# A change to a kernel

A Trainium2 kernel in Tile for eight cores. Each change is traced through the code before it is run; then its result is given, and at the end why.

## The inputs

From the reference program:

~~~python
kernel_name = 'mk_flamingo_gated_d1_seqx_r4_0c01fd'
~~~

The reference program's inputs, by name, type and shape, before any split over the cores:

~~~text
x: bfloat16 [16, 128, 256]
ctx_1024: bfloat16 [16, 128, 256]
g_xattn: bfloat16 [1]
g_ffn: bfloat16 [1]
L0_xattn_igate_w: bfloat16 [8, 768]
L0_xattn_igate_b: bfloat16 [8]
L0_xattn_fgate_w: bfloat16 [8, 768]
L0_xattn_fgate_b: bfloat16 [8]
L0_xattn_norm_w: bfloat16 [256]
L0_ffn_rw1: bfloat16 [256, 1024]
L0_ffn_rb1: bfloat16 [1024]
L0_ffn_rw2: bfloat16 [1024, 8]
L0_ffn_rb2: bfloat16 [8]
L0_ffn_ew1: bfloat16 [8, 256, 1024]
L0_ffn_eb1: bfloat16 [8, 1024]
L0_ffn_ew2: bfloat16 [8, 1024, 256]
L0_ffn_eb2: bfloat16 [8, 256]
~~~

## The kernel

This version passes the check below.

~~~python
import contextlib
import concourse.bass as bass
from concourse import mybir
from concourse.kernels.custom_comms.operand import get_peer_info
from concourse.libnrt import PhysicalAddress, logical_to_physical_core_id
F32 = mybir.dt.float32
BF16 = mybir.dt.bfloat16
F16 = mybir.dt.float16
I32 = mybir.dt.int32
U32 = mybir.dt.uint32
ALU = mybir.AluOpType
ACTF = mybir.ActivationFunctionType
AX = mybir.AxisListType
ENG = mybir.EngineType
CORES = ("core_a", "core_b", "hbm")
P = 128
NS = 520
ST = 104
NST = NS // ST
CAP = 1024.0
G = 40
def input_shard_spec():
    return {
        "x": (CORES, None, None),
        "ctx_1024": (CORES, None, None),
    }
def core(arm, logical):
    return PhysicalAddress.from_phys(logical_to_physical_core_id(logical, arm.node_id_4), node_id=arm.node_id_4)
def kernel(tc, ins, outs):
    nc = tc.nc
    out = outs[0]
    pid = nc.vector.partition_id()
    with (
        tc.sbuf_pool(name="const", bufs=1) as cp,
        tc.sbuf_pool(name="work", bufs=1) as wp,
        tc.sbuf_pool(name="hbuf", bufs=3) as hp,
        tc.psum_pool(name="psA", bufs=4) as pA,
        contextlib.ExitStack() as stack,
        tc.manual_schedule(engines={ENG.PE, ENG.Activation, ENG.DVE, ENG.Pool}),
    ):
        def bank(shape, dt=F32, name="pa"):
            return pA.tile(shape, dt, tag="a", name=name)
        xs = wp.tile([P, 2, 256], BF16, name="xs")
        cs = wp.tile([P, 2, 256], BF16, name="cs")
        nc.sync.dma_start(out=xs[:], in_=ins["x"].rearrange("b s c -> s b c"))
        nc.scalar.dma_start(out=cs[:], in_=ins["ctx_1024"].rearrange("b s c -> s b c"))
        gw = wp.tile([8, 2, 768], BF16, name="gw")
        nc.sync.dma_start(out=gw[:, 0, :], in_=ins["L0_xattn_igate_w"][:, :])
        nc.scalar.dma_start(out=gw[:, 1, :], in_=ins["L0_xattn_fgate_w"][:, :])
        brow = wp.tile([1, 160], BF16, name="brow")
        nc.vector.memset(brow[:], 0.0)
        wz = cp.tile([P, 512], BF16, name="wz")
        nc.vector.memset(wz[:], 0.0)
        ones = cp.tile([P, 256], BF16, name="ones")
        nc.vector.memset(ones[:], 1.0)
        nc.sync.dma_start(out=brow[0:1, 32:40], in_=ins["L0_xattn_igate_b"][:].unsqueeze(0))
        nc.scalar.dma_start(out=brow[0:1, 96:104], in_=ins["L0_xattn_fgate_b"][:].unsqueeze(0))
        nc.scalar.preload_act_table_set("natural_log_exp_and_others")
        eps = cp.tile([P, 1], F32, name="eps")
        nc.vector.memset(eps[:], 1e-5)
        one1 = cp.tile([P, 1], F32, name="one1")
        nc.vector.memset(one1[:], 1.0)
        epb = cp.tile([P, 1], F32, name="epb")
        nc.vector.memset(epb[:], 1e-6 * 1e-5 ** 0.5)
        onesf = cp.tile([P, P], F32, name="onesf")
        nc.vector.memset(onesf[:], 1.0)
        wT = wp.tile([P, 6, 160], BF16, name="wT")
        nc.vector.memset(wT[:], 0.0)
        ahl = wp.tile([P, P], BF16, name="ahl")
        nc.vector.memset(ahl[:], 0.0)
        mhl = wp.tile([P, P], BF16, name="mhl")
        nc.vector.memset(mhl[:], 0.0)
        rw1 = wp.tile([P, 2, 1024], BF16, name="rw1")
        nwg = wp.tile([P, 258], BF16, name="nwg")
        brows = wp.tile([P, P], BF16, name="brows")
        nc.vector.memset(brows[64:P, :], 0.0)
        rb2 = wp.tile([1, 8], BF16, name="rb2")
        rw2 = wp.tile([P, 8, 8], BF16, name="rw2")
        eb2 = wp.tile([8, 256], BF16, name="eb2")
        w1 = [wp.tile([P, 2, 1024], BF16, name=f"w1_{e}") for e in range(8)]
        w2 = [wp.tile([P, 8, 256], BF16, name=f"w2_{e}") for e in range(8)]
        def load_w(e):
            nc.sync.dma_start(out=w1[e][:], in_=ins["L0_ffn_ew1"][e].rearrange("(k p) h -> p k h", p=P))
            nc.sync.dma_start(out=w2[e][:], in_=ins["L0_ffn_ew2"][e].rearrange("(k p) c -> p k c", p=P))
        nc.sync.dma_start(out=rw1[:], in_=ins["L0_ffn_rw1"].rearrange("(k p) h -> p k h", p=P))
        nc.sync.dma_start(out=nwg[:, 256:257], in_=ins["g_xattn"][:].partition_broadcast(P))
        nc.sync.dma_start(out=nwg[:, 257:258], in_=ins["g_ffn"][:].partition_broadcast(P))
        nc.sync.dma_start(out=nwg[:, 0:256], in_=ins["L0_xattn_norm_w"][:].partition_broadcast(P))
        nc.sync.dma_start(out=brows[64:72, :], in_=ins["L0_ffn_rb1"][:].rearrange("(k p) -> k p", p=P))
        nc.sync.dma_start(out=brows[0:64, :], in_=ins["L0_ffn_eb1"].rearrange("e (k p) -> (e k) p", p=P))
        nc.sync.dma_start(out=rw2[:], in_=ins["L0_ffn_rw2"].rearrange("(k p) e -> p k e", p=P))
        load_w(0)
        nc.sync.dma_start(out=rb2[:], in_=ins["L0_ffn_rb2"][:].unsqueeze(0))
        nc.sync.dma_start(out=eb2[:], in_=ins["L0_ffn_eb2"][:, :])
        for e in range(1, 8):
            load_w(e)
        call = wp.tile([8, 8], BF16, name="call")
        every = [wp.tile([P, 8, 256], BF16, name=f"every{b}") for b in range(2)]
        cc = stack.enter_context(
            tc.collective(replica_groups=[list(range(8))], shared_outs=[call[:], every[0][:], every[1][:]], sems=3)
        )
        d0 = cp.tile([P, P], F32, name="d0")
        nc.gpsimd.iota(d0[:], [[1, P]], base=0, channel_multiplier=-1, allow_small_or_imprecise_dtypes=True)
        ident = cp.tile([P, P], BF16, name="ident")
        nc.vector.tensor_scalar(ident[:], d0[:], 0.0, None, ALU.is_equal)
        selv = cp.tile([P, 16], F32, name="selv")
        nc.gpsimd.iota(selv[:], [[-32, 2], [-1, 8]], base=0, channel_multiplier=1, allow_small_or_imprecise_dtypes=True)
        sel0 = cp.tile([P, 16], F32, name="sel0")
        nc.gpsimd.tensor_scalar(sel0[:], selv[:], 0.0, None, ALU.is_equal)
        sels = cp.tile([P, 16], F32, name="sels")
        nc.gpsimd.tensor_scalar(sels[:], selv[:], 64.0, None, ALU.is_equal)
        nc.gpsimd.tensor_tensor(sels[:], sels[:], sel0[:], ALU.add)
        sel = cp.tile([P, 16, P], BF16, name="sel")
        nc.gpsimd.tensor_copy(out=sel[:], in_=sels[:].unsqueeze(2).broadcast_to([P, 16, P]))
        sel5 = sel[:].rearrange("p (b c j) s -> p b c j s", b=2, c=2)
        vau = wp.tile([P, 2, 8, 33], BF16, name="vau")
        nc.gpsimd.memset(vau[:, :, :, 32:33], 1.0)
        vs = wp.tile([P, 2, 8], F32, name="vs")
        iota8 = cp.tile([P, 8], F32, name="iota8")
        nc.gpsimd.iota(iota8[:], [[1, 8]], base=0, channel_multiplier=0, allow_small_or_imprecise_dtypes=True)
        iota1 = cp.tile([P, 256], F16, name="iota1")
        nc.gpsimd.iota(iota1[:], [[1, 256]], base=1, channel_multiplier=0, allow_small_or_imprecise_dtypes=True)
        iotas = cp.tile([P, NS], F16, name="iotas")
        nc.gpsimd.iota(iotas[:], [[1, NS]], base=0, channel_multiplier=0, allow_small_or_imprecise_dtypes=True)
        tri = cp.tile([8, 8], F32, name="tri")
        nc.gpsimd.iota(tri[:], [[1, 8]], base=0, channel_multiplier=-1, allow_small_or_imprecise_dtypes=True)
        nc.gpsimd.tensor_scalar(tri[:], tri[:], 0.0, None, ALU.is_gt)
        trb = cp.tile([8, P], BF16, name="trb")
        slot = cp.tile([P, NST], F32, name="slot")
        nc.gpsimd.iota(slot[:], [[ST, NST]], base=0, channel_multiplier=1, allow_small_or_imprecise_dtypes=True)
        slot7 = cp.tile([P, 2], F32, name="slot7")
        nc.gpsimd.iota(slot7[:], [[P, 2]], base=0, channel_multiplier=1, allow_small_or_imprecise_dtypes=True)
        identf = cp.tile([P, P], F32, name="identf")
        nc.gpsimd.tensor_scalar(identf[:], d0[:], 0.0, None, ALU.is_equal)
        upper = cp.tile([P, P], BF16, name="upper")
        nc.gpsimd.tensor_scalar(upper[:], d0[:], 0.0, None, ALU.is_gt)
        mask = cp.tile([P, P], BF16, name="mask")
        st = {}
        def ln_stats(src, b, nm):
            if nm not in st:
                st[nm] = (
                    wp.tile([P, 2, 6], F32, name=f"st{nm}"),
                    wp.tile([P, 2, 2], F32, name=f"mv{nm}"),
                    wp.tile([P, 2], F32, name=f"rs{nm}"),
                )
            s_, mv, _ = st[nm]
            nc.vector.bn_stats(out=s_[:, b, :], in_=src[:, b, :])
            nc.vector.bn_aggr(out=mv[:, b, :], in_=s_[:, b, :])
        def ln_rstd(nm, bs=slice(0, 2)):
            _, mv, rs = st[nm]
            nc.scalar.activation(rs[:, bs], mv[:, bs, 1], ACTF.Ln, bias=eps[:])
            nc.scalar.activation(rs[:, bs], rs[:, bs], ACTF.Exp, scale=-0.5)
        def ln_apply(src, dst, b, nm, eng):
            _, mv, rs = st[nm]
            eng.tensor_scalar(dst[:, b, :], src[:, b, :], mv[:, b, 0:1], rs[:, b:b + 1], ALU.subtract, ALU.mult)
        with tc.psum_pool(name="psE", bufs=3) as pE, tc.psum_pool(name="psW", bufs=1) as pW:
            def small(shape, dt=F32, name="pe"):
                return pE.tile(shape, dt, tag="e", name=name)
            pwm = pW.tile([P, 512], F32, name="pwm")
            gates_ = []
            def warm(n, gate=None):
                for _ in range(n):
                    if gate is None:
                        nc.tensor.matmul(pwm[:], wz[:, 0:P], wz[:], start=True, stop=True)
                    else:
                        nc.tensor.matmul(pwm[0:1, :], gate[:], wz[:], start=True, stop=True)
            def gate():
                t = wp.tile([P, 1], BF16, name=f"gt{len(gates_)}")
                gates_.append(t)
                nc.vector.memset(t[:], 0.0)
                return t
            def tp(src, b, name):
                pt = small([P, 2, P], BF16, name=name)
                for c in range(2):
                    nc.tensor.transpose(pt[:, c, :], src[:, b, c * P:(c + 1) * P], ident[:])
                return pt
            cT = wp.tile([P, 2, 256], BF16, name="cT")
            qT = wp.tile([P, 2, 256], BF16, name="qT")
            q = wp.tile([P, 2, 256], BF16, name="q")
            xT = wp.tile([P, 2, 256], BF16, name="xT")
            warm(5)
            for b in range(2):
                ln_stats(xs, b, "1")
            ln_rstd("1")
            nc.vector.tensor_scalar(mask[:], d0[:], 0.0, -30000.0, ALU.is_lt, ALU.mult)
            for b in range(2):
                pt = tp(cs, b, "ptc")
                nc.vector.tensor_copy(out=cT[:, :, b * P:(b + 1) * P], in_=pt[:])
            pw = small([P, 6, 2, 8], BF16, name="pw")
            for j in range(6):
                for i in range(2):
                    nc.tensor.transpose(pw[:, j, i, :], gw[:, i, j * P:(j + 1) * P], ident[0:8, 0:8])
            nc.scalar.copy(wT[:, :, 32:160].rearrange("p j (g x) -> p j g x", x=64)[:, :, :, 0:8], pw[:])
            warm(3)
            pls = []
            def mask_mm():
                pl = bank([P, 2, 2, P], name="pl")
                nc.tensor.matmul(
                    pl[:].rearrange("p b c s -> p (b c) s"), ident[:],
                    mask[:].unsqueeze(1).broadcast_to([P, 4, P]), start=True, stop=False, skip_group_check=True,
                )
                pls.append(pl)
            mask_mm()
            for b in range(2):
                ln_apply(xs, q, b, "1", nc.vector)
            for b in range(2):
                pt = tp(q, b, "ptq")
                if b:
                    nc.scalar.copy(qT[:, :, b * P:(b + 1) * P], pt[:])
                else:
                    nc.vector.tensor_copy(out=qT[:, :, b * P:(b + 1) * P], in_=pt[:])
            for b in range(2):
                c3 = cs[:, b, :].rearrange("p (h d) -> p h d", d=32)
                nc.vector.tensor_reduce(vs[:, b, :], c3, AX.X, ALU.add)
            vw = wp.tile([P, 2, 8, 32], BF16, name="vw")
            nwt3 = nwg[:, 0:256].rearrange("p (h d) -> p h d", d=32)
            for b in range(2):
                c3 = cs[:, b, :].rearrange("p (h d) -> p h d", d=32)
                nc.vector.scalar_tensor_tensor(
                    vau[:, b, :, 0:32], vs[:, b, :].unsqueeze(2).broadcast_to([P, 8, 32]), -1.0 / 32, c3, ALU.mult, ALU.add
                )
                nc.gpsimd.tensor_tensor(vw[:, b], vau[:, b, :, 0:32], nwt3, ALU.mult)
            pg = small([P, P], name="pg")
            lst = [(brow[0:1, 32:160], ones[0:1, 0:P]), (brow[0:1, 0:P], ones[0:1, 0:P])]
            for j in (2, 3, 4, 5, 0, 1):
                for b in range(2):
                    lo = 32 - 32 * b
                    src = qT if j < 2 else cT
                    lst.append((wT[:, j, lo:lo + P], src[:, j % 2, b * P:(b + 1) * P]))
            for i, (l, r) in enumerate(lst):
                nc.tensor.matmul(pg[:], l, r, start=(i == 0), stop=(i == len(lst) - 1))
            fz = wp.tile([G, P], F32, name="fz")
            ab = wp.tile([G, P], F32, name="ab")
            ig = wp.tile([G, P], F32, name="ig")
            nc.scalar.activation(ab[:], pg[64:64 + G, :], ACTF.Abs)
            nc.scalar.activation(ab[:], ab[:], ACTF.Exp, scale=-1.0)
            nc.scalar.activation(ab[:], ab[:], ACTF.Ln, bias=one1[0:G, :])
            nc.vector.tensor_scalar(fz[:], pg[64:64 + G, :], 0.0, None, ALU.min)
            nc.vector.tensor_copy(out=ig[:], in_=pg[0:G, :])
            qk = []
            for j in range(4):
                pq = small([P, 2, 2, P], name="pq")
                for b in range(2):
                    for c in range(2):
                        nc.tensor.matmul(
                            pq[:, b, c, :],
                            cT[32 * j:32 * j + 32, c, b * P:(b + 1) * P],
                            qT[32 * j:32 * j + 32, c, b * P:(b + 1) * P],
                            start=True, stop=True,
                        )
                qs = wp.tile([P, 512], BF16, name=f"qk{j}")
                nc.scalar.activation(
                    qs[:], pq[:].rearrange("p b c s -> p (b c s)"), ACTF.Copy, scale=32.0 ** -0.5
                )
                qk.append(qs)
                if j < 3:
                    mask_mm()
            pb_ = small([P, 72], BF16, name="pbias")
            nc.tensor.transpose(pb_[:], brows[0:72, :], ident[0:72, 0:72])
            bcol = wp.tile([P, 72], F32, name="bcol")
            tg = wp.tile([P, 2], F32, name="tg")
            nc.scalar.activation(tg[:], nwg[:, 256:258], ACTF.Exp, scale=-2.0)
            lf = wp.tile([G, P], F32, name="lf")
            nc.vector.tensor_tensor(lf[:], fz[:], ab[:], ALU.subtract)
            F = wp.tile([G, P], F32, name="F")
            nc.vector.tensor_tensor_scan(F[:], onesf[0:G, :], lf[:], 0.0, ALU.mult, ALU.add)
            a = wp.tile([G, P], F32, name="a")
            nc.vector.tensor_tensor(a[:], ig[:], F[:], ALU.subtract)
            M = wp.tile([G, P], F32, name="M")
            nc.vector.tensor_tensor_scan(M[:], a[:], a[:], -3.0e38, ALU.max, ALU.max)
            nc.gpsimd.tensor_copy(out=ahl[0:G, :], in_=a[:])
            nc.gpsimd.tensor_tensor(ahl[64:64 + G, :], a[:], ahl[0:G, :], ALU.subtract)
            nc.vector.tensor_scalar(mhl[0:G, :], M[:], -1.0, None, ALU.mult)
            nc.vector.scalar_tensor_tensor(mhl[64:64 + G, :], M[:], -1.0, mhl[0:G, :], ALU.mult, ALU.subtract)
            mxd = wp.tile([G, P], F32, name="mxd")
            nc.vector.tensor_tensor(mxd[:], F[:], M[:], ALU.add)
            nc.vector.tensor_copy(out=bcol[:], in_=pb_[:])
            nc.gpsimd.tensor_scalar(tg[:], tg[:], 1.0, None, ALU.add)
            nc.vector.reciprocal(tg[:], tg[:])
            nc.gpsimd.tensor_scalar(tg[:], tg[:], 2.0, -1.0, ALU.mult, ALU.add)
            nc.vector.tensor_copy(out=trb[:], in_=tri[:, bass.ds(pid, 1)].broadcast_to([8, P]))
            for b in range(2):
                nc.gpsimd.memset(every[b][:], 0.0)
            eT7 = wp.tile([P, 2, 256], BF16, name="eT7")
            nc.gpsimd.memset(eT7[:], 0.0)
            eS = []
            for i in range(3):
                eS.append(wp.tile([P, 2, 256], BF16, name=f"eS{i}"))
                nc.gpsimd.memset(eS[i][:], 0.0)
            base = wp.tile([P, 9], F32, name="base")
            nc.gpsimd.memset(base[:, 0:1], 0.0)
            CT = []
            D = []
            for j in range(4):
                nc.tensor.matmul(pls[j][:], ahl[:], sel5[:, :, :, j, :], start=False, stop=False, skip_group_check=True)
                for b in range(2):
                    for c in range(2):
                        nc.tensor.matmul(
                            pls[j][:, b, c, :], sel5[:, b, c, j, :], mhl[:], start=False, stop=True, skip_group_check=True
                        )
                d = wp.tile([P, 512], BF16, name=f"D{j}")
                nc.scalar.activation(d[:], pls[j][:].rearrange("p b c s -> p (b c s)"), ACTF.Exp)
                D.append(d)
            for j in range(4):
                C = wp.tile([P, 2, 2, P], BF16, name=f"C{j}")
                nc.vector.tensor_tensor(C[:].rearrange("p b c s -> p (b c s)"), qk[j][:], D[j][:], ALU.mult)
                CT.append(C)
            pmx = small([P, G], name="pmx")
            nc.tensor.transpose(pmx[:], mxd[:], identf[0:G, 0:G])
            nx = wp.tile([P, 2, 8], F32, name="nx")
            for b in range(2):
                nc.scalar.activation(nx[:, b, :], pmx[:, 32 * b:32 * b + 8], ACTF.Exp, scale=-1.0)
            pcw = [bank([P, 8, 32], name="pcw") for b in range(2)]
            cv = [small([P, 8, 33], name="pc") for b in range(2)]
            for h in (0, 4, 1, 5, 2, 6, 3, 7):
                for b in range(2):
                    nc.tensor.matmul(cv[b][:, h, :], CT[h % 4][:, b, h // 4, :], vau[:, b, h, :], start=True, stop=True)
                    nc.tensor.matmul(pcw[b][:, h, :], CT[h % 4][:, b, h // 4, :], vw[:, b, h, :], start=True, stop=True)
            warm(7)
            nrm = wp.tile([P, 2, 8], F32, name="nrm")
            n2 = wp.tile([P, 2, 8], F32, name="n2")
            cw = wp.tile([P, 2, 8, 32], F32, name="cw")
            sq = wp.tile([P, 2, 8, 32], F32, name="sq")
            vr = wp.tile([P, 2, 8], F32, name="vr")
            x1 = wp.tile([P, 2, 256], F32, name="x1")
            xn = wp.tile([P, 2, 256], BF16, name="xn")
            def normalizer(b):
                nc.vector.scalar_tensor_tensor(nrm[:, b, :], cv[b][:, :, 32], -1.0, nx[:, b, :], ALU.mult, ALU.max)
                nc.vector.tensor_tensor(nrm[:, b, :], cv[b][:, :, 32], nrm[:, b, :], ALU.max)
            nc.scalar.activation(sq[:, 1], cv[1][:, :, 0:32], ACTF.Square)
            normalizer(0)
            nc.scalar.activation(sq[:, 0], cv[0][:, :, 0:32], ACTF.Square)
            normalizer(1)
            nc.scalar.activation(n2[:], nrm[:], ACTF.Square, bias=epb[:], scale=1e-5 ** 0.5)
            nc.scalar.activation(cw[:, 1], pcw[1][:], ACTF.Copy, scale=tg[:, 0:1])
            for b in (1, 0):
                nc.vector.tensor_reduce(vr[:, b, :], sq[:, b], AX.X, ALU.add)
            nc.vector.scalar_tensor_tensor(vr[:], vr[:], 1.0 / 32, n2[:], ALU.mult, ALU.add)
            nc.scalar.activation(vr[:], vr[:], ACTF.Ln)
            nc.scalar.activation(vr[:], vr[:], ACTF.Exp, scale=-0.5)
            warm(6, gate())
            nc.gpsimd.tensor_tensor(cw[:, 1], cw[:, 1], vr[:, 1, :].unsqueeze(2).broadcast_to([P, 8, 32]), ALU.mult)
            nc.gpsimd.tensor_tensor(x1[:, 1, :], cw[:, 1].rearrange("p h d -> p (h d)"), xs[:, 1, :], ALU.add)
            nc.vector.tensor_tensor(cw[:, 0], pcw[0][:], vr[:, 0, :].unsqueeze(2).broadcast_to([P, 8, 32]), ALU.mult)
            nc.vector.scalar_tensor_tensor(
                x1[:, 0, :], cw[:, 0].rearrange("p h d -> p (h d)"), tg[:, 0:1], xs[:, 0, :], ALU.mult, ALU.add
            )
            ln_stats(x1, 0, "2")
            ln_rstd("2", slice(0, 1))
            warm(4, gate())
            ln_stats(x1, 1, "2")
            ln_rstd("2", slice(1, 2))
            ln_apply(x1, xn, 0, "2", nc.vector)
            ln_apply(x1, xn, 1, "2", nc.vector)
            for b in range(2):
                pt = tp(xn, b, "ptx")
                if b:
                    nc.vector.tensor_copy(out=xT[:, :, b * P:(b + 1) * P], in_=pt[:])
                else:
                    nc.scalar.copy(xT[:, :, b * P:(b + 1) * P], pt[:])
            xh = wp.tile([P, 2, 256], BF16, name="xh")
            nc.gpsimd.tensor_copy(out=xh[:, 0, :], in_=x1[:, 1, :])
            nc.gpsimd.tensor_tensor(xh[:, 1, :], x1[:, 1, :], xh[:, 0, :], ALU.subtract)
            hr = wp.tile([P, 8, 256], BF16, name="hr")
            plg = [small([P, 8], name="plg") for b in range(2)]
            for b in range(2):
                nc.tensor.matmul(plg[b][:], ones[0:1, 0:P], rb2[:], start=True, stop=False)
            def logit(m):
                for b in range(2):
                    nc.tensor.matmul(plg[b][:], hr[:, m, b * P:(b + 1) * P], rw2[:, m, :], start=False, stop=(m == 7))
            for m in range(8):
                pr = bank([P, 256], name="pr")
                for k in range(2):
                    nc.tensor.matmul(pr[:], rw1[:, k, m * P:(m + 1) * P], xT[:, k, :], start=(k == 0), stop=(k == 1))
                if m % 2:
                    nc.vector.tensor_scalar(hr[:, m, :], pr[:], bcol[:, 64 + m:65 + m], 0.0, ALU.add, ALU.max)
                else:
                    nc.scalar.activation(hr[:, m, :], pr[:], ACTF.Relu, bias=bcol[:, 64 + m:65 + m])
                if m >= 4:
                    logit(m - 4)
            for m in range(4, 8):
                logit(m)
            warm(4)
            v8 = wp.tile([P, 2, 8], F32, name="v8")
            ix = wp.tile([P, 2, 8], U32, name="ix")
            for b in range(2):
                nc.vector.max(v8[:, b, :], plg[b][:])
            for b in range(2):
                nc.vector.max_index(ix[:, b, :], v8[:, b, :], plg[b][:])
            oh = wp.tile([P, 2, 2, 8], BF16, name="oh")
            nc.vector.tensor_tensor(
                oh[:],
                ix[:, :, 0:2].unsqueeze(3).broadcast_to([P, 2, 2, 8]),
                iota8[:].unsqueeze(1).unsqueeze(1).broadcast_to([P, 2, 2, 8]),
                ALU.is_equal,
            )
            mk = wp.tile([P, 2, 8], BF16, name="mk")
            nc.vector.tensor_tensor(mk[:], oh[:, :, 0, :], oh[:, :, 1, :], ALU.add)
            ppos = small([P, 3, 8], name="ppos")
            nc.tensor.matmul(ppos[:, 2, :], ones[:, 0:P], mk[:, 0, :], start=True, stop=False)
            nc.tensor.matmul(ppos[:, 2, :], ones[:, 0:P], mk[:, 1, :], start=False, stop=True)
            nc.tensor.matmul(ppos[:, 0, :], upper[:], mk[:, 0, :], start=True, stop=True)
            nc.tensor.matmul(ppos[:, 1, :], ones[:, 0:P], mk[:, 0, :], start=True, stop=False)
            nc.tensor.matmul(ppos[:, 1, :], upper[:], mk[:, 1, :], start=False, stop=True)
            meta = wp.tile([1, 8], I32, name="meta")
            nc.vector.tensor_scalar(meta[0:1, 0:8], ppos[0:1, 2, :], 1.0, None, ALU.max)
            posm = wp.tile([P, 2, 8], F32, name="posm")
            nc.vector.scalar_tensor_tensor(posm[:], ppos[:, 0:2, :], 1.0, mk[:], ALU.add, ALU.mult)
            cntm = wp.tile([1, 8], BF16, name="cntm")
            nc.vector.tensor_copy(out=cntm[:], in_=ppos[0:1, 2, :])
            nn = wp.tile([P, 8], F32, name="nn")
            nc.vector.tensor_scalar(nn[:], ppos[:, 2, :], 1.0, None, ALU.max)
        inc_n = cc.remote_dma_broadcast_einops(call[:], cntm[:], remote_sem=cc.sems[2], repeat="R p f -> S (R p) f")
        with (
            tc.psum_pool(name="psX", bufs=2, reuse_waits="tile") as pX,
            tc.psum_pool(name="psO", bufs=1, reuse_waits="tile") as pO,
        ):
            poT = []
            for i in range(2):
                t = pO.tile([P, 2, 256], F32, name=f"po{i}")
                nc.tensor.matmul(t[:].rearrange("p c n -> p (c n)"), wz[:, 0:P], wz[:], start=True, stop=True)
                poT.append(t)
            def mkPe(e):
                Pe = hp.tile([P, 2, 256], BF16, name="Pe", tag="Pe")
                for b in range(2):
                    nc.vector.tensor_scalar(Pe[:, b, :], iota1[:], posm[:, b, e:e + 1], None, ALU.is_equal)
                return Pe
            Pes = {0: mkPe(0)}
            reason = "counts of 256 tokens per expert, made above"
            _, ns = nc.values_load_multi_w_load_instructions(
                meta[0:1, 0:8], engines=[ENG.PE, ENG.Activation, ENG.DVE, ENG.Pool], min_val=1, max_val=256,
                skip_runtime_bounds_check_because=reason,
            )
            rT = [nc.tensor.shape_register(e) for e in range(8)]
            rA = [nc.scalar.shape_register(e) for e in range(8)]
            rB = [nc.scalar.shape_register(8 + e) for e in range(8)]
            rV = [nc.vector.shape_register(e) for e in range(8)]
            rW = {e: nc.vector.shape_register(8 + e) for e in (2, 5)}
            for g4 in range(2):
                es = range(4 * g4, 4 * g4 + 4)
                nc.tensor.move_shape([rT[e] for e in es], [[(1, ns[e])] for e in es])
                nc.scalar.move_shape([rA[e] for e in es], [[(1, ns[e]), (256, 2)] for e in es])
                nc.scalar.move_shape([rB[e] for e in es], [[(1, ns[e])] for e in es])
                nc.vector.move_shape([rV[e] for e in es], [[(1, ns[e])] for e in es])
            offs = [0]
            for e in range(6):
                offs.append(nc.s_assert_within(
                    offs[-1] + ns[e], 0, 512 + e, skip_runtime_bounds_check_because="the counts add up to 512 or less"
                ))
            eT = wp.tile([P, 2, NS + 256], BF16, name="eT")
            xes, hs = {}, {}
            def gather(e):
                px = pX.tile([P, 2, 256], F32, name="px", tag="x")
                for c in range(2):
                    for b in range(2):
                        nc.tensor.matmul(
                            px[:, c, :].shape_from_register(rT[e]),
                            xn[:, b, c * P:(c + 1) * P],
                            Pes[e][:, b, :].shape_from_register(rT[e]),
                            start=(b == 0), stop=(b == 1),
                        )
                xe = hp.tile([P, 2, 256], BF16, name="xe", tag="xe")
                nc.scalar.activation(xe[:].shape_from_register(rA[e]), px[:].shape_from_register(rA[e]), ACTF.Copy)
                xes[e] = xe
            def layer1(e):
                h = hp.tile([P, 8, 256], BF16, name="h", tag="h")
                hs[e] = h
                for m2 in range(4):
                    ph = bank([P, 2, 256], name="ph")
                    for mm in range(2):
                        m = 2 * m2 + mm
                        for k in range(2):
                            nc.tensor.matmul(
                                ph[:, mm, :].shape_from_register(rT[e]),
                                w1[e][:, k, m * P:(m + 1) * P],
                                xes[e][:, k, :].shape_from_register(rT[e]),
                                start=(k == 0), stop=(k == 1),
                            )
                    for mm in range(2):
                        m = 2 * m2 + mm
                        b_ = bcol[:, 8 * e + m:8 * e + m + 1]
                        if m2 % 2 == 0:
                            nc.vector.tensor_scalar(
                                h[:, m, :].shape_from_register(rV[e]), ph[:, mm, :].shape_from_register(rV[e]),
                                b_, 0.0, ALU.add, ALU.max,
                            )
                        else:
                            nc.scalar.activation(
                                h[:, m, :].shape_from_register(rB[e]), ph[:, mm, :].shape_from_register(rB[e]),
                                ACTF.Relu, bias=b_,
                            )
            def layer2(e):
                po = poT[e % 2]
                pos = [po[:, 0, :], po[:, 1, :]]
                if e == 7:
                    pos[1] = bank([P, 256], name="po7")[:]
                for c in range(2):
                    for k in range(8):
                        nc.tensor.matmul(
                            pos[c].shape_from_register(rT[e]),
                            w2[e][:, k, c * P:(c + 1) * P],
                            hs[e][:, k, :].shape_from_register(rT[e]),
                            start=(k == 0), stop=(k == 7),
                        )
                if e == 7:
                    nc.scalar.activation(
                        eT7[:, 0, :].shape_from_register(rB[7]), pos[0].shape_from_register(rB[7]), ACTF.Copy
                    )
                    nc.vector.tensor_copy(
                        out=eT7[:, 1, :].shape_from_register(rV[7]), in_=pos[1].shape_from_register(rV[7])
                    )
                    return
                dst = eT[:, :, bass.ds(offs[e], 256)]
                if e == 6:
                    nc.scalar.copy(dst, po[:])
                    return
                t = eS[e % 3]
                if e in (2, 5):
                    nc.vector.tensor_copy(out=t[:].shape_from_register(rW[e]), in_=po[:].shape_from_register(rW[e]))
                else:
                    nc.scalar.activation(t[:].shape_from_register(rA[e]), po[:].shape_from_register(rA[e]), ACTF.Copy)
                pend.append((dst, t))
            pend = []
            def compact():
                for dst, t in pend:
                    nc.gpsimd.tensor_copy(out=dst, in_=t[:])
                pend.clear()
            inc = wp.tile([P, 8], F32, name="inc")
            off = wp.tile([P, 8], F32, name="off")
            g = wp.tile([P, 2, 8], F32, name="g")
            gp = wp.tile([P, 2, 2, 8], F32, name="gp")
            gj = wp.tile([P, 2, 2], F32, name="gj")
            pb = wp.tile([P, 2, 2], F32, name="pb")
            def offsets():
                nc.vector.tensor_tensor_scan(inc[:], onesf[:, 0:8], nn[:], 0.0, ALU.mult, ALU.add)
                nc.vector.tensor_tensor(pb[:, :, 1], v8[:, :, 1], v8[:, :, 0], ALU.subtract)
                nc.scalar.activation(pb[:, :, 1], pb[:, :, 1], ACTF.Exp)
                nc.vector.tensor_tensor(off[:], inc[:], nn[:], ALU.subtract)
                nc.vector.scalar_tensor_tensor(
                    g[:], posm[:], -1.0, off[:].unsqueeze(1).broadcast_to([P, 2, 8]), ALU.add, ALU.add
                )
                nc.vector.memset(g[:, :, 7:8], 2.0 * NS)
                nc.vector.tensor_tensor(
                    ge[:], slot[:].unsqueeze(2).broadcast_to([P, NST, 8]), off[:].unsqueeze(1).broadcast_to([P, NST, 8]), ALU.is_ge
                )
                nc.vector.tensor_tensor(gp[:], oh[:], g[:].unsqueeze(2).broadcast_to([P, 2, 2, 8]), ALU.mult)
                nc.vector.tensor_scalar(pb[:, :, 0], pb[:, :, 1], 1.0, None, ALU.add)
                nc.vector.tensor_reduce(gj[:], gp[:], AX.X, ALU.add)
                nc.vector.reciprocal(pb[:, :, 0], pb[:, :, 0])
                nc.gpsimd.tensor_tensor(pb[:, :, 1], pb[:, :, 1], pb[:, :, 0], ALU.mult)
                nc.gpsimd.tensor_scalar(pb[:], pb[:], tg[:, 1:2], None, ALU.mult)
                nc.gpsimd.tensor_tensor(ohp[:], oh[:], pb[:].unsqueeze(3).broadcast_to([P, 2, 2, 8]), ALU.mult)
                nc.gpsimd.tensor_tensor(pd[:], ohp[:, :, 0, :], ohp[:, :, 1, :], ALU.add)
                nc.gpsimd.tensor_copy(out=pd7[:], in_=pd[:, :, 7])
            wd = wp.tile([P, 2, 8], BF16, name="wd")
            pd = wp.tile([P, 2, 8], F32, name="pd")
            pd7 = wp.tile([P, 2], BF16, name="pd7")
            ge = wp.tile([P, NST, 8], F32, name="ge")
            db = wp.tile([P, 8], F32, name="db")
            nb = wp.tile([P, NST], F32, name="nb")
            keep = wp.tile([P, NST], F32, name="keep")
            ohp = wp.tile([P, 2, 2, 8], F32, name="ohp")
            Gs = [[wp.tile([P, NS], BF16, name=f"G{b}{j}") for j in range(2)] for b in range(2)]
            def onehots(eng, b):
                for j in range(2):
                    eng.tensor_scalar(Gs[b][j][:], iotas[:], gj[:, b, j:j + 1], pb[:, b, j:j + 1], ALU.is_equal, ALU.mult)
            over = wp.tile([P, 2, 8], F32, name="over")
            def counts():
                pcn = pX.tile([P, 8], F32, tag="x", name="pcn")
                nc.tensor.matmul(pcn[:], trb[:], call[:], start=True, stop=True)
                nc.vector.scalar_tensor_tensor(
                    over[:], posm[:], -CAP, pcn[:].unsqueeze(1).broadcast_to([P, 2, 8]), ALU.add, ALU.add
                )
                nc.vector.tensor_tensor(base[:, 1:9], off[:], pcn[:], ALU.subtract)
                nc.vector.tensor_scalar(keep7[:], slot7[:], pcn[:, 7:8], CAP, ALU.add, ALU.is_lt)
            def weights():
                nc.gpsimd.tensor_tensor(db[:], base[:, 1:9], base[:, 0:8], ALU.subtract)
                nc.gpsimd.tensor_scalar(over[:], over[:], 0.5, None, ALU.is_lt)
                nc.gpsimd.tensor_tensor(wd[:], over[:], pd[:], ALU.mult)
                nc.gpsimd.tensor_tensor(ge[:], ge[:], db[:].unsqueeze(1).broadcast_to([P, NST, 8]), ALU.mult)
            def keeps():
                nc.vector.tensor_reduce(nb[:], ge[:], AX.X, ALU.add)
                nc.vector.scalar_tensor_tensor(keep[:], slot[:], -CAP, nb[:], ALU.add, ALU.is_lt)
            GT = wp.tile([ST, NST, 2, P], BF16, name="GT")
            wdT = wp.tile([8, 2, P], BF16, name="wdT")
            GT7 = wp.tile([P, 2, 2, P], BF16, name="GT7")
            keep7 = wp.tile([P, 2], F32, name="keep7")
            wsl7 = wp.tile([P, 2], F32, name="wsl7")
            def onehot_T7(ts):
                for t in ts:
                    pt = pX.tile([P, 2, P], BF16, tag="x", name="ppt7")
                    for b in range(2):
                        nc.tensor.transpose(pt[:, b, :], Pes[7][:, b, t * P:(t + 1) * P], ident[:])
                    if t:
                        nc.vector.tensor_copy(out=GT7[:, t], in_=pt[:])
                    else:
                        nc.scalar.copy(GT7[:, t], pt[:])
            def onehot_T(s):
                pt = pX.tile([ST, 2, P], F32, tag="x", name="ppt")
                for b in range(2):
                    for j in range(2):
                        nc.tensor.matmul(pt[:, b, :], Gs[b][j][:, s * ST:(s + 1) * ST], ident[:], start=(j == 0), stop=(j == 1))
                if s % 2:
                    nc.vector.tensor_copy(out=GT[:, s], in_=pt[:])
                else:
                    nc.scalar.copy(GT[:, s], pt[:])
            def slot_weights():
                pt = pX.tile([P, 2, P], BF16, tag="x", name="pwd")
                for b in range(2):
                    nc.tensor.transpose(pt[0:8, b, :], wd[:, b, :], ident[:])
                nc.vector.tensor_copy(out=wdT[:], in_=pt[0:8])
            def slot_weights7():
                ps = pX.tile([P, 8], F32, tag="x", name="pws")
                for t in range(2):
                    for b in range(2):
                        nc.tensor.matmul(
                            ps[:, t:t + 1], Pes[7][:, b, t * P:(t + 1) * P], pd7[:, b:b + 1],
                            start=(b == 0), stop=(b == 1),
                        )
                nc.vector.tensor_tensor(wsl7[:], ps[:, 0:2], keep7[:], ALU.mult)
            eo = wp.tile([ST, NST, 256], BF16, name="eo")
            y = wp.tile([P, 2, 256], BF16, name="y")
            eo7 = wp.tile([P, 2, 256], BF16, name="eo7")
            def scaled(dst, pt, w, dve):
                pf = pt if isinstance(pt, bass.AP) else pt[:]
                if dve:
                    nc.vector.tensor_scalar(dst, pf, w, None, ALU.mult)
                else:
                    nc.scalar.activation(dst, pf, ACTF.Copy, scale=w)
            def combine(s, bs=(0, 1)):
                for b in bs:
                    nc.tensor.matmul(py[b][:], GT[:, s, b, :], eo[:, s, :], start=False, stop=False)
            def turn(pt, src, s, n):
                for c in range(2):
                    if pt.dtype == F32:
                        nc.tensor.matmul(
                            pt[:, c * P:(c + 1) * P], src[:, c, s * n:(s + 1) * n], ident[:], start=True, stop=True
                        )
                    else:
                        nc.tensor.transpose(pt[:, c * P:(c + 1) * P], src[:, c, s * n:(s + 1) * n], ident[:])
            def split(s):
                if s == 3:
                    pet = poT[0][0:ST, 0, :]
                else:
                    pet = bank([ST, 256], BF16, name="pet") if s == 2 else pX.tile([ST, 256], BF16, tag="x", name="pet")
                turn(pet, eT, s, ST)
                scaled(eo[:, s, :], pet, keep[0:ST, s:s + 1], s % 2 == 0)
            gather(0)
            Pes[1] = mkPe(1)
            for e in (6, 7):
                Pes[e] = wp.tile([P, 2, 256], BF16, name=f"Pe{e}")
                for b in range(2):
                    nc.gpsimd.tensor_scalar(Pes[e][:, b, :], iota1[:], posm[:, b, e:e + 1], None, ALU.is_equal)
            gather(1)
            Pes[2] = mkPe(2)
            layer1(0)
            nc.vector.move_shape([rW[e] for e in (2, 5)], [[(1, ns[e]), (256, 2)] for e in (2, 5)])
            offsets()
            for e in range(8):
                if e + 2 < 8:
                    gather(e + 2)
                if e + 3 < 6:
                    Pes[e + 3] = mkPe(e + 3)
                if e + 1 < 8:
                    layer1(e + 1)
                if e == 1:
                    onehot_T7((0,))
                if e == 2:
                    cc.wait_inc(cc.sems[2], inc_n, acquire=[call[:]])
                    counts()
                    for b in range(2):
                        onehots(nc.vector, b)
                    weights()
                    onehot_T7((1,))
                if e == 4:
                    keeps()
                if e == 6:
                    slot_weights()
                for s in {3: (0,), 4: (1,), 5: (3,)}.get(e, ()):
                    onehot_T(s)
                if 3 <= e < 7:
                    nc.tensor.matmul(poT[e % 2][:].rearrange("p c n -> p (c n)"), wz[:, 0:P], wz[:], start=True, stop=True)
                layer2(e)
                compact()
                if e == 2:
                    slot_weights7()
                for s in {4: (2,), 5: (4,)}.get(e, ()):
                    onehot_T(s)
            py = [bank([P, 256], name="py") for b in range(2)]
            for b in range(2):
                nc.tensor.matmul(py[b][:], wdT[:, b, :], eb2[:], start=True, stop=False)
                for i in range(2 * b):
                    nc.tensor.matmul(py[b][:], ident[:], xh[:, i, :], start=False, stop=False)
            for s in range(4):
                split(s)
            split(4)
            combine(0)
            combine(1)
            for t in range(2):
                pet = poT[0][:, 1, :] if t else pX.tile([P, 256], BF16, tag="x", name="pet7")
                turn(pet, eT7, t, P)
                scaled(eo7[:, t, :], pet, wsl7[:, t:t + 1], t == 0)
                combine(2 + t)
            combine(4)
            for b in range(2):
                for t in range(2):
                    nc.tensor.matmul(py[b][:], GT7[:, t, b, :], eo7[:, t, :], start=False, stop=(t == 1))
            nc.vector.tensor_tensor(y[:, 0, :], py[0][:], x1[:, 0, :], ALU.add)
            nc.scalar.copy(y[:, 1, :], py[1][:])
        for arm in tc.SwitchCoreId([ENG.Pool], n=512):
            rank = arm.logical % 8
            to = core(arm, arm.logical - rank)
            for b in range(2):
                cc.remote_dma(
                    every[b][:, rank, :], y[:, b, :], remote_sem=cc.sems[b],
                    pid=to.pnc, routing_id=to.rid, dma_engine_mask=get_peer_info(arm.pa, to).peer_dma_mask,
                )
            if rank == 0:
                got = sum(get_peer_info(core(arm, arm.logical + r), to).peer_dma_mask.bit_count() for r in range(8))
                for b in range(2):
                    cc.wait_inc(cc.sems[b], got, acquire=[every[b][:]])
        for b in range(2):
            nc.sync.dma_start(out=out.rearrange("(r b) s c -> b s r c", b=2)[b], in_=every[b][:])
~~~

## The check

Each version is built for the chip and then run in the instruction-level simulator with its race detector on. The run must end, and the outputs must be finite and agree with the reference within bounds. A version can fail by a data race, a semaphore race, a deadlock, NaN or inf, wrong values, a read of memory that it has not written, or a refusal by the build. The simulator fills memory that was never written with NaN and refuses most reads of bytes that still belong to an earlier tile. Tile gives a tile its slot at its first write; tiles of one tag take their slots in the order in which the code first writes them, while other ready work may be reordered; a deadlock over slots is found when the kernel is built. The race detector takes semaphore waits and drains, with what follows from them, as order. Queue order serves between TensorE's matmuls and transposes, except in the row-tile case below; on another engine it does not order a compute instruction's write after an earlier compute instruction's read, whatever the distance. It also counts as data races, when nothing orders them, two engines on one PSUM bank and 32-partition quadrant, reads included; two matmuls from different row tiles of one tiling mode into one bank and quadrant; and two Pool instructions in which different Q7 cores both read or both write the same 16 partitions, the cores being counted from each operand's start partition. A wait on an engine's compute instruction covers its earlier compute instructions. Most reads of SBUF or PSUM bytes last written under another tensor's name are refused, padding included.

## Change 1, to the kernel above

~~~diff
--- before.py
+++ after.py
@@ -14,8 +14,8 @@
 ENG = mybir.EngineType
 CORES = ("core_a", "core_b", "hbm")
 P = 128
-NS = 520
-ST = 104
+NS = 512
+ST = 128
 NST = NS // ST
 CAP = 1024.0
 G = 40
@@ -358,9 +358,6 @@
                     nc.vector.tensor_copy(out=xT[:, :, b * P:(b + 1) * P], in_=pt[:])
                 else:
                     nc.scalar.copy(xT[:, :, b * P:(b + 1) * P], pt[:])
-            xh = wp.tile([P, 2, 256], BF16, name="xh")
-            nc.gpsimd.tensor_copy(out=xh[:, 0, :], in_=x1[:, 1, :])
-            nc.gpsimd.tensor_tensor(xh[:, 1, :], x1[:, 1, :], xh[:, 0, :], ALU.subtract)
             hr = wp.tile([P, 8, 256], BF16, name="hr")
             plg = [small([P, 8], name="plg") for b in range(2)]
             for b in range(2):
@@ -409,7 +406,7 @@
             cntm = wp.tile([1, 8], BF16, name="cntm")
             nc.vector.tensor_copy(out=cntm[:], in_=ppos[0:1, 2, :])
             nn = wp.tile([P, 8], F32, name="nn")
-            nc.vector.tensor_scalar(nn[:], ppos[:, 2, :], 1.0, None, ALU.max)
+            nc.vector.tensor_copy(out=nn[:], in_=ppos[:, 2, :])
         inc_n = cc.remote_dma_broadcast_einops(call[:], cntm[:], remote_sem=cc.sems[2], repeat="R p f -> S (R p) f")
         with (
             tc.psum_pool(name="psX", bufs=2, reuse_waits="tile") as pX,
@@ -428,7 +425,7 @@
             Pes = {0: mkPe(0)}
             reason = "counts of 256 tokens per expert, made above"
             _, ns = nc.values_load_multi_w_load_instructions(
-                meta[0:1, 0:8], engines=[ENG.PE, ENG.Activation, ENG.DVE, ENG.Pool], min_val=1, max_val=256,
+                meta[0:1, 0:8], engines=[ENG.PE, ENG.Activation, ENG.DVE], min_val=1, max_val=256,
                 skip_runtime_bounds_check_because=reason,
             )
             rT = [nc.tensor.shape_register(e) for e in range(8)]
@@ -442,11 +439,6 @@
                 nc.scalar.move_shape([rA[e] for e in es], [[(1, ns[e]), (256, 2)] for e in es])
                 nc.scalar.move_shape([rB[e] for e in es], [[(1, ns[e])] for e in es])
                 nc.vector.move_shape([rV[e] for e in es], [[(1, ns[e])] for e in es])
-            offs = [0]
-            for e in range(6):
-                offs.append(nc.s_assert_within(
-                    offs[-1] + ns[e], 0, 512 + e, skip_runtime_bounds_check_because="the counts add up to 512 or less"
-                ))
             eT = wp.tile([P, 2, NS + 256], BF16, name="eT")
             xes, hs = {}, {}
             def gather(e):
@@ -492,8 +484,10 @@
             def layer2(e):
                 po = poT[e % 2]
                 pos = [po[:, 0, :], po[:, 1, :]]
-                if e == 7:
+                if e >= 6:
                     pos[1] = bank([P, 256], name="po7")[:]
+                if e == 6:
+                    nc.tensor.matmul(pos[1], wz[:, 0:P], wz[:, 0:256], start=True, stop=True)
                 for c in range(2):
                     for k in range(8):
                         nc.tensor.matmul(
@@ -512,7 +506,8 @@
                     return
                 dst = eT[:, :, bass.ds(offs[e], 256)]
                 if e == 6:
-                    nc.scalar.copy(dst, po[:])
+                    nc.scalar.copy(dst[:, 0, :], pos[0])
+                    nc.vector.tensor_copy(out=dst[:, 1, :], in_=pos[1])
                     return
                 t = eS[e % 3]
                 if e in (2, 5):
@@ -530,12 +525,15 @@
             g = wp.tile([P, 2, 8], F32, name="g")
             gp = wp.tile([P, 2, 2, 8], F32, name="gp")
             gj = wp.tile([P, 2, 2], F32, name="gj")
+            offI = wp.tile([1, 8], I32, name="offI")
+            offs = []
             pb = wp.tile([P, 2, 2], F32, name="pb")
             def offsets():
                 nc.vector.tensor_tensor_scan(inc[:], onesf[:, 0:8], nn[:], 0.0, ALU.mult, ALU.add)
                 nc.vector.tensor_tensor(pb[:, :, 1], v8[:, :, 1], v8[:, :, 0], ALU.subtract)
                 nc.scalar.activation(pb[:, :, 1], pb[:, :, 1], ACTF.Exp)
                 nc.vector.tensor_tensor(off[:], inc[:], nn[:], ALU.subtract)
+                nc.vector.tensor_copy(out=offI[:], in_=off[0:1, :])
                 nc.vector.scalar_tensor_tensor(
                     g[:], posm[:], -1.0, off[:].unsqueeze(1).broadcast_to([P, 2, 8]), ALU.add, ALU.add
                 )
@@ -640,7 +638,7 @@
                         nc.tensor.transpose(pt[:, c * P:(c + 1) * P], src[:, c, s * n:(s + 1) * n], ident[:])
             def split(s):
                 if s == 3:
-                    pet = poT[0][0:ST, 0, :]
+                    pet = poT[0][:, 0, :]
                 else:
                     pet = bank([ST, 256], BF16, name="pet") if s == 2 else pX.tile([ST, 256], BF16, tag="x", name="pet")
                 turn(pet, eT, s, ST)
@@ -656,6 +654,15 @@
             layer1(0)
             nc.vector.move_shape([rW[e] for e in (2, 5)], [[(1, ns[e]), (256, 2)] for e in (2, 5)])
             offsets()
+            reason = "the counts add up to 512"
+            _, offs = nc.values_load_multi_w_load_instructions(
+                offI[0:1, 0:6], engines=[ENG.Pool], min_val=0, max_val=NS, skip_runtime_bounds_check_because=reason
+            )
+            _, off6 = nc.values_load_multi_w_load_instructions(
+                offI[0:1, 6:7], engines=[ENG.Activation, ENG.DVE], min_val=0, max_val=NS,
+                skip_runtime_bounds_check_because=reason,
+            )
+            offs = list(offs) + list(off6)
             for e in range(8):
                 if e + 2 < 8:
                     gather(e + 2)
@@ -676,37 +683,31 @@
                     keeps()
                 if e == 6:
                     slot_weights()
-                for s in {3: (0,), 4: (1,), 5: (3,)}.get(e, ()):
+                for s in {3: (0,), 4: (1,), 5: (2,)}.get(e, ()):
                     onehot_T(s)
-                if 3 <= e < 7:
+                if 3 <= e < 6:
                     nc.tensor.matmul(poT[e % 2][:].rearrange("p c n -> p (c n)"), wz[:, 0:P], wz[:], start=True, stop=True)
                 layer2(e)
                 compact()
                 if e == 2:
                     slot_weights7()
-                for s in {4: (2,), 5: (4,)}.get(e, ()):
+                for s in {5: (3,)}.get(e, ()):
                     onehot_T(s)
             py = [bank([P, 256], name="py") for b in range(2)]
             for b in range(2):
                 nc.tensor.matmul(py[b][:], wdT[:, b, :], eb2[:], start=True, stop=False)
-                for i in range(2 * b):
-                    nc.tensor.matmul(py[b][:], ident[:], xh[:, i, :], start=False, stop=False)
-            for s in range(4):
+            for s in range(NST):
                 split(s)
-            split(4)
-            combine(0)
-            combine(1)
             for t in range(2):
-                pet = poT[0][:, 1, :] if t else pX.tile([P, 256], BF16, tag="x", name="pet7")
+                pet = bank([P, 256], BF16, name="pet7") if t else pX.tile([P, 256], BF16, tag="x", name="pet7")
                 turn(pet, eT7, t, P)
                 scaled(eo7[:, t, :], pet, wsl7[:, t:t + 1], t == 0)
-                combine(2 + t)
-            combine(4)
+            for s in range(NST):
+                combine(s)
             for b in range(2):
                 for t in range(2):
                     nc.tensor.matmul(py[b][:], GT7[:, t, b, :], eo7[:, t, :], start=False, stop=(t == 1))
-            nc.vector.tensor_tensor(y[:, 0, :], py[0][:], x1[:, 0, :], ALU.add)
-            nc.scalar.copy(y[:, 1, :], py[1][:])
+                nc.vector.tensor_tensor(y[:, b, :], py[b][:], x1[:, b, :], ALU.add)
         for arm in tc.SwitchCoreId([ENG.Pool], n=512):
             rank = arm.logical % 8
             to = core(arm, arm.logical - rank)
~~~

### Trace

1. The diff, hunk by hunk.
 - `NS` 520→512 and `ST` 104→128, so `NST` goes 5→4. This touches `iotas`, `slot`, `Gs`, `eT`, `GT`, `eo`, `ge`, `nb` and `keep`.
 - `xh` and its two Pool writes go.
 - `nn` becomes a plain copy of the counts, without max 1.
 - Pool leaves the `meta` load, and the `offs` sums go.
 - `layer2`: expert 6 puts its second half in a psA bank, zeroed first. ACT and DVE copy one half each into `eT`.
 - `offI` [1,8] I32 is added and written in `offsets()`. Two register loads follow.
 - `split(3)` uses all 128 partitions of `poT[0]`.
 - The `onehot_T` schedule changes, and the `poT` clear before `layer2(6)` goes.
 - Tail: `pet7` for t=1 moves to a psA bank, the combines are regrouped, and `y` is made by DVE adds for both b.

2. Do shapes agree at ST=128? `slot` is p+128t for t=0..3, covering 0..511. `Gs[b][j][:, s*ST:(s+1)*ST]` ends at 512 for s=3, exactly NS. The `pt` of `onehot_T` is [128,2,128] F32, 1 KiB, inside a 2 KiB bank. `keep[0:ST, s:s+1]` is [128,1] with s≤3. F16 holds integers to 2048 exactly, so `iotas` stays exact. The marker `2.0 * NS` = 1024 lies outside 0..511, so expert 7 rows never match. `eT` is 768 wide, and the largest allowed start, 512, plus 256 is 768. All in range.

3. What follows for an expert with zero tokens? `meta` keeps the max with 1, so `ns` ≥ 1 and every shape register still moves one column. `nn` is now 0 there, so `off[e+1]` equals `off[e]`. That expert's one column, from an all-zero `Pe`, is finite, and for experts 0 to 5 the next expert's 256-wide copy overwrites it. `ge` ties at equal offsets, and the `db` sum telescopes to the last tied expert, the owner. The real counts sum to 512 (256 tokens, two choices each), so every slot fits NS=512. Dropping the max is consistent with the smaller NS.

4. Who writes `offI` before the loads? `nc.vector.tensor_copy(out=offI[:], in_=off[0:1, :])` follows the subtraction that makes `off`; the values are whole, so the conversion is exact. The loads stand after `offsets()` in code, and Tile sees the write to `offI`. `offs` is rebound in `kernel` before the expert loop, and `layer2` reads it late: six Pool values plus one gives indices 0..6, and e=7 returns before `offs[e]`. Pool uses 0..5 through `compact`, ACT and DVE use 6; each set of engines matches its load. No remaining Pool instruction uses `ns`. Could the loads deadlock? ACT's wait is on a DVE copy that needs only `inc` and `nn`; the DVE chain's wait on ACT is for the `Exp`, which ACT issues before its load. No cycle.

5. Is `eT` fully written before `split` reads it? Each compact copies all 256 columns of an `eS` buffer that was memset whole, at off[0]=0 up to off[5], with steps of at most 256, so there is no gap. Expert 6 covers off6..off6+256. With counts near 64, off6 is about 384 and coverage reaches 640 > 512. A gap needs n6+n7 > 256. The old limit was 520, so the requirement has loosened.

6. Expert 6 in PSUM: does the removed clear matter? `poT[0]` was cleared at e=4 and then written by expert 4; at e=6 only ns[6] columns of `po[:, 0, :]` are rewritten. `nc.scalar.copy(dst[:, 0, :], pos[0])` reads all 256, so the rest is expert 4's stale output under the same tile name, or zeros. The Trainium skill's PSUM page says `first_mm` clears bits, not data, so these bytes stay readable and finite. In `eT` they land past off6+n6, where `GT` rows are zero because expert 7 is masked and nobody else owns those slots. Finite times zero adds nothing. For `pos[1]`, the fresh bank gets a 256-column matmul of zeros first, so DVE reads only written bytes.

7. Do ACT and DVE collide on a bank at e=6? ACT reads `poT[0]`; DVE reads a psA bank. They are different banks, and the writes go to different c rows of `eT`. Earlier Pool compacts overlap those columns, but Tile orders same-tensor accesses across engines. A bf16 destination at an odd element is 2-byte aligned, which the SBUF page allows. DVE reads one PSUM operand. Legal.

8. Do psA slots run out? After `layer1(7)` the tag order is po7(6), po7(7), py0, py1, pet(s=2), pet7(t=1). Four slots: py0 and py1 stay live; pet needs po7(6) released by its DVE copy, pet7 needs po7(7) released by the DVE copy into `eT7`. Both copies are issued earlier and depend on no later PE work. psX: split 0 and 1 take both slots, and pet7(t=0) waits for the DVE scaling of split 0. Closed.

9. `split(3)`: `pet = poT[0][:, 0, :]` is F32, so `turn` takes the matmul branch, two halves of 128 columns each with start and stop. The second start clears only bits, so the first half's data stays. ACT's read of expert 6 from that bank is ordered before by Tile. For t=1, `pet7` is BF16 and takes the transpose branch with matching dtype.

10. Does `py` accumulate correctly? Each b has its own bank and one `start=True` from `wdT`/`eb2`. Combines 0..3 follow with start false, then two `GT7` matmuls. `GT` 0,1,2 are filled at e=3,4,5 and 3 after `layer2(5)`; `onehots` ran at e=2. `eo[:, s, :]` exists for all four s. The residual of b=1, once through `xh`, is now the F32 `x1[:, 1, :]` in the DVE add, counted once. No other reader of `xh` remains.

11. Weighing: the riskiest new access is the full-width read of `pos[0]` for expert 6 without a clear. It is closed by the e=4 write to the same tile and the zero rows of `GT`. What is left is a skewed n6+n7 above 256 and whether the builder takes a one-element load; neither shows a fault in the printed lines. The forecast is a pass.

Verdict before the run: it passes the check (chance of passing: 85 in 100).

### Result

The version passed the check.

## Why change 1 passed

A near version read memory that it had not written, or went out of bounds:

~~~text
concourse.bass_interp.WorkerFailure: Worker process crashed during simulation: 1 (exit code 1), 2 (exit code 1), 3 (exit code 1), 4 (exit code 1), 5 (exit code 1), 6 (exit code 1), 7 (exit code 1), 8 (exit code 1)
Worker 1 raised RuntimeError: Attempt to read data for psum tensor po7_1232 (id: 86) accessed memory that's potentially conflicting with
- pr_556 (line 42, id: 30)
- ph_883 (line 42, id: 50)
- ph_1206 (line 42, 
~~~

From that version to this one:

~~~diff
--- before.py
+++ after.py
@@ -487,4 +487,6 @@
                 if e >= 6:
                     pos[1] = bank([P, 256], name="po7")[:]
+                if e == 6:
+                    nc.tensor.matmul(pos[1], wz[:, 0:P], wz[:, 0:256], start=True, stop=True)
                 for c in range(2):
                     for k in range(8):
@@ -684,5 +686,5 @@
                 for s in {3: (0,), 4: (1,), 5: (2,)}.get(e, ()):
                     onehot_T(s)
-                if 3 <= e < 7:
+                if 3 <= e < 6:
                     nc.tensor.matmul(poT[e % 2][:].rearrange("p c n -> p (c n)"), wz[:, 0:P], wz[:], start=True, stop=True)
                 layer2(e)
~~~

The riskiest place is expert 6's second half. `pos[1] = bank([P, 256], name="po7")[:]` is a fresh psA tile, and the expert's matmuls write only `ns[6]` of its columns through `rT[e]`, while `nc.vector.tensor_copy(out=dst[:, 1, :], in_=pos[1])` reads all 256. The line that keeps this right is `nc.tensor.matmul(pos[1], wz[:, 0:P], wz[:, 0:256], start=True, stop=True)`, which writes every column under that tile's name first.

The near version lacked that line. Its message says that a read of psum tensor `po7_1232` met memory potentially conflicting with `pr_556`, `ph_883` and `ph_1206`, earlier tiles of the same tag "a". The instruction is not named; the DVE copy of expert 6 is the likely reader, since expert 7's reads carry `rB[7]` and `rV[7]`. The deciding rule is the check's: most reads of bytes last written under another tensor's name are refused.

The other half needs no clear at e=6: `poT[0]` was filled whole by the clear at e=4 under the same name. Its stale tail lands in `eT` beyond expert 6's rows, where `GT` is zero because `g[:, :, 7:8]` is set to `2.0 * NS`. That explains why `3 <= e < 6` is enough.

On a chip. No chip run of this version is shown, and a pass in the simulator leaves that open.

The trace in hindsight. Step 6 decided it: the zero matmul covers the 256 columns that DVE reads, and `poT[0]` keeps its own bytes. Step 8's tag order holds, since `layer1(7)` runs at e=6 before `layer2(6)`, and its release argument stands. In step 5, "A gap needs n6+n7 > 256" recounts correctly as off6+256 < 512. The doubt left in step 11, the one-element load, is settled for build and simulator. The skewed n6+n7 above 256 is not run.

To carry over. When a register-shaped matmul result moves to a fresh PSUM tile and a later copy reads the full width, check that some instruction writes every column under the new tile's name; an older tile of the same name may need no new clear.
